# A change to a kernel

A Trainium2 kernel in raw Bass. Each change is traced through the code before it is run; then its result is given, and at the end why.

## The inputs

The reference program's inputs, by name, type and shape:

~~~text
r_bottom_output: float32 [512, 128]
ids: int32 [512, 26]
tbl_0: float32 [1250, 128]
tbl_1: float32 [1250, 128]
tbl_2: float32 [1250, 128]
tbl_3: float32 [1250, 128]
tbl_4: float32 [1000, 128]
tbl_5: float32 [1250, 128]
tbl_6: float32 [1000, 128]
tbl_7: float32 [125000, 128]
tbl_8: float32 [1000, 128]
tbl_9: float32 [1250, 128]
tbl_10: float32 [1250, 128]
tbl_11: float32 [1000, 128]
tbl_12: float32 [12500, 128]
tbl_13: float32 [12500, 128]
tbl_14: float32 [1000, 128]
tbl_15: float32 [1000, 128]
tbl_16: float32 [1000, 128]
tbl_17: float32 [1000, 128]
tbl_18: float32 [1000, 128]
tbl_19: float32 [1000, 128]
tbl_20: float32 [1250, 128]
tbl_21: float32 [12500, 128]
tbl_22: float32 [1250, 128]
tbl_23: float32 [1000, 128]
tbl_24: float32 [1000, 128]
tbl_25: float32 [1000, 128]
W_top1: float32 [479, 512]
b_top1: float32 [512]
W_top2: float32 [512, 256]
b_top2: float32 [256]
W_top3: float32 [256, 1]
~~~

## The kernel

This version passes the check below.

~~~python
from contextlib import ExitStack
import concourse.bass as bass
from concourse import mybir
P = 128
B = 512
D = 128
FIELDS = 26
FEATS = FIELDS + 1
TILES = B // P
QUAD = 32
QUADS = P // QUAD
ONEHOT = [4, 6, 8, 11, 14, 15, 16, 17, 18, 19, 23, 24]
GATHERED = [f for f in range(FIELDS) if f not in ONEHOT]
NH = len(ONEHOT)
NG = len(GATHERED)
FEATURE_OF_SLOT = [0] + [1 + f for f in ONEHOT + GATHERED]
ROWS = 1000
OH_P = 125
OH_J = ROWS // OH_P
WHOLE = OH_P // 16 * 16
HALF = OH_J * D // 2
DELTAS = FEATS // 2
PAIRS = FEATS * DELTAS
ZCH = 3
PAIR_CHUNKS = [[0], [1, 2]]
ZI = FEATS // ZCH
ZK = ZI * DELTAS
H1 = 512
H2 = 256
N1 = H1 // P
GROUP_SIZES = [[4, 4, 4, 2], [4, 4, 4, 2], [4, 4, 4, 2], [4, 4, 3, 2, 1]]
GROUPS = [[list(range(1 + NH + sum(sizes[:g]), 1 + NH + sum(sizes[:g + 1]))) for g in range(len(sizes))]
          for sizes in GROUP_SIZES]
HALVES = 2
LATE_CHUNKS = 2
PER_BANK = QUAD // HALVES
PIECES = 4
PER_PIECE = QUAD // PIECES
WEIGHT_LOADS = 8
N2 = H2 // P
RAW_BUFS = 3
SPLIT_BUFS = 3
EMB_BUFS = 3
WARM_UPS = [10, 7]
SPREAD_FIRST = 7
SPREAD_AGAIN = [0, 1, 3, 4, 7]
ALU = mybir.AluOpType
ACT = mybir.ActivationFunctionType
F32 = mybir.dt.float32
F16 = mybir.dt.float16
F32R = mybir.dt.float32r
I32 = mybir.dt.int32
U32 = mybir.dt.uint32
def work_order():
    def passes(chunks, part, spreads=()):
        out = []
        for i, j in enumerate(chunks):
            out.append(("pass", j, part))
            out += [("bcast", n) for n in spreads[i:i + 1]]
        return out
    steps = [("warm", 0), ("bcast", 0), ("warm", 1)] + \
        [("ids", 0), ("onehot", 0, 0), ("prepare", 0, 0), ("onehot", 0, 1), ("prepare", 0, 1)] + \
        [("ids", n) for n in range(1, 5)] + [("prepare", 1)] + [("ids", n) for n in range(5, SPREAD_FIRST)] + \
        passes(range(0, 4), 0, [1, 2, 3, 4]) + passes(range(0, 4), 1) + \
        passes(range(4, 8), 0, [5, 6]) + passes(range(4, 8), 1) + [("bcast", n) for n in range(7, 11)]
    between = {0: [("ids", 7), ("ids", 8)], 1: [("ids", 9), ("ids", 10), ("bottom", 0), ("bottom_out", 0)],
               2: [("bcast", 11), ("ids", 11), ("turn", 0, 0)], 3: [("turn", 0, 1)],
               5: [("turn", 0, 2)], 6: [("turn", 0, 3)],
               8: [("turn", 1, 0)], 9: [("turn", 1, 1)], 10: [("turn", 1, 2)]}
    for n in range(NH):
        if 1 <= n < NH - 1:
            steps.append(("product", n))
        if n + 1 < NH:
            steps.append(("onehot", n + 1))
        if n + 2 < NH:
            steps.append(("prepare", n + 2))
        if n < NH - 1:
            steps.append(("product_out", n))
        steps += between.get(n, [])
    return steps + [
        ("first", 0), ("first_out", 0), ("late", 0), ("gram", 0, 0), ("gram", 0, 1), ("late", 1), ("turn", 1, 3),
        ("base", 0, 1), ("gram", 0, 2), ("turn", 2, 0), ("gram", 0, 3), ("relayout", 0), ("pack", 0), ("late", 2),
        ("late", 3), ("product_out", NH - 1), ("base", 0, 0), ("pairs", 0, 0), ("turn", 2, 1), ("pairs", 0, 1),
        ("gram", 1, 0), ("gram", 1, 1), ("layer1", 0, 0), ("layer1", 0, 1), ("gram", 1, 2), ("turn", 2, 2),
        ("turn", 2, 3), ("gram", 1, 3), ("relayout", 1), ("pack", 1), ("layer2", 0), ("sum", 0), ("pairs", 1, 0),
        ("gram", 2, 0), ("pairs", 1, 1), ("base", 1, 0), ("layer1", 1, 0), ("turn", 3, 0), ("gram", 2, 1),
        ("base", 1, 1), ("gram", 2, 2), ("turn", 3, 1), ("layer1", 1, 1), ("gram", 2, 3), ("relayout", 2),
        ("pack", 2), ("layer2", 1), ("sum", 1), ("turn", 3, 2), ("base", 2, 1), ("turn", 3, 3), ("pairs", 2, 0),
        ("base", 2, 0), ("turn", 3, 4), ("pairs", 2, 1), ("gram", 3, 0), ("layer1", 2, 0), ("layer1", 2, 1),
        ("gram", 3, 1), ("gram", 3, 2), ("gram", 3, 3), ("relayout", 3), ("pack", 3), ("layer2", 2), ("sum", 2),
        ("pairs", 3, 0), ("base", 3, 0), ("base", 3, 1), ("pairs", 3, 1), ("base", 3, 2), ("layer1", 3, 0),
        ("layer1", 3, 1), ("layer2", 3), ("sum", 3), ("dot", 3)]
def dlrm_tower(nc, x, out):
    with ExitStack() as ctx:
        def sb(name, shape, dt=F32):
            return ctx.enter_context(nc.sbuf_tensor(name, shape, dt))
        def sem(name):
            return ctx.enter_context(nc.semaphore(name))
        idx = sb("idx", [P, TILES, FIELDS], I32)
        ids_int = sb("ids_int", [NH, B], I32)
        ids_row = sb("ids_row", [P, B], F16)
        pick = sb("pick", [P, NH], F16)
        ids_rel = sb("ids_rel", [P, NH, B], F16)
        emb = sb("emb", [P, EMB_BUFS, NG, D])
        bottom = sb("bottom", [P, TILES, D])
        bottom_t = sb("bottom_t", [D, B])
        feat = sb("feat", [D, B, QUAD])
        table = sb("table", [P, RAW_BUFS, OH_J * D])
        table_hi = sb("table_hi", [P, SPLIT_BUFS, OH_J * D], F32R)
        table_lo = sb("table_lo", [P, SPLIT_BUFS, OH_J * D], F32R)
        onehot = sb("onehot", [P, OH_J, B], F32R)
        minus_row = sb("minus_row", [P, 1])
        row_copy = sb("row_copy", [P, 1])
        ident = sb("ident", [P, P])
        z = sb("z", [P, FEATS + DELTAS, QUAD])
        pairs = sb("pairs", [P, ZCH, ZI, DELTAS])
        z_t = sb("z_t", [P, ZCH * P])
        w1 = sb("w1", [P, ZCH + 1, H1])
        w2 = sb("w2", [P, N1, H2])
        w3 = sb("w3", [P, N2])
        w3_rows = sb("w3_rows", [P, H2])
        b1 = sb("b1", [P, N1])
        b2 = sb("b2", [P, N2])
        b2_rows = sb("b2_rows", [P, H2])
        h1 = sb("h1", [P, N1, P])
        h2 = sb("h2", [P, N2, P])
        h2_rows = sb("h2_rows", [P, H2])
        weighted = sb("weighted", [P, H2])
        y_cols = sb("y_cols", [P, TILES - 1])
        y = sb("y", [1, P])
        turn = ctx.enter_context(nc.psum_tensor("turn", [P, 2, 512], F32))
        gps = ctx.enter_context(nc.psum_tensor("gps", [P, 2, 2, 512], F32))
        mps = ctx.enter_context(nc.psum_tensor("mps", [P, 2, 512], F32))
        idx_in = [sem(f"idx_in{i}") for i in range(2)]
        bottom_in = sem("bottom_in")
        ids_in = sem("ids_in")
        ids_row_zero = sem("ids_row_zero")
        ids_row_ready = sem("ids_row_ready")
        pick_ready = sem("pick_ready")
        ids_spread = sem("ids_spread")
        table_in = [sem(f"table_in{i}") for i in range(RAW_BUFS)]
        w_in = sem("w_in")
        gathered = [[sem(f"gathered{t}_{g}") for g in range(len(GROUPS[t]))] for t in range(TILES)]
        minus_row_ready = sem("minus_row_ready")
        ident_zero = sem("ident_zero")
        ident_ready = sem("ident_ready")
        bottom_turned = sem("bottom_turned")
        ids_ready = sem("ids_ready")
        hi_first_half = sem("hi_first_half")
        hi_ready = sem("hi_ready")
        lo_first_half = sem("lo_first_half")
        lo_ready = sem("lo_ready")
        onehot_ready = sem("onehot_ready")
        onehot_used = sem("onehot_used")
        product_done = sem("product_done")
        product_out = sem("product_out")
        first_done = sem("first_done")
        first_out = sem("first_out")
        turned = sem("turned")
        turn_free = [sem(f"turn_free{i}") for i in range(2)]
        gram_done = sem("gram_done")
        z_ready = sem("z_ready")
        z_all_ready = sem("z_all_ready")
        pairs_act = sem("pairs_act")
        pairs_dve = sem("pairs_dve")
        z_turned = sem("z_turned")
        l1_done = sem("l1_done")
        l1_third_done = sem("l1_third_done")
        h1_act = sem("h1_act")
        h1_dve = sem("h1_dve")
        l2_done = sem("l2_done")
        h2_rows_ready = sem("h2_rows_ready")
        y_cols_ready = sem("y_cols_ready")
        l2_last_done = sem("l2_last_done")
        h2_act = sem("h2_act")
        h2_dve = sem("h2_dve")
        dot_done = sem("dot_done")
        out_done = sem("out_done")
        steps = work_order()
        turn_use = {step: u for u, step in enumerate(s for s in steps if s[0] in ("bottom", "turn", "pairs", "dot"))}
        turn_count = {step: n + 1 for n, step in enumerate(s for s in steps if s[0] == "turn")}
        def groups_until(t):
            return max(n for step, n in turn_count.items() if step[1] == t)
        def l1_out(t, m):
            if t < TILES - 1:
                bank = mps[:, 1 - m // 2, :]
            else:
                bank = (gps[:, t % 2 - 1, 1, :], gps[:, t % 2 - 1, 1, :], gps[:, t % 2 - 1, 0, :], mps[:, 0, :])[m]
            return bank[:, m % 2 * P:(m % 2 + 1) * P]
        def l2_out(t, m=0):
            if t < TILES - 1:
                return mps[:, 1, 2 * P:2 * P + H2]
            return gps[:, t % 2 - 1, 1 - m, 2 * P:3 * P]
        def base_outputs(t, part):
            if t < TILES - 1:
                return (2 * part, 2 * part + 1)
            return ((0, 1), (2,), (3,))[part]
        def turn_bank(step):
            return turn_use[step] % 2
        def product_bank(n):
            return gps[:, n % 2, 0, :] if n < NH - 1 else gps[:, 1, 1, :]
        def first_bank():
            return gps[:, 1, 0, 0:P]
        def product_columns(n):
            return slice(P if n == NH - 1 else 0, B)
        def spread_bank(n):
            first = [mps[:, 0, :], mps[:, 1, :], product_bank(1), gps[:, 0, 1, :], gps[:, 1, 1, :],
                     turn[:, 0, :], turn[:, 1, :]]
            while n >= SPREAD_FIRST:
                n = SPREAD_AGAIN[n - SPREAD_FIRST]
            return first[n]
        def chunks_of(step):
            return range(OH_J // 2 * step[2], OH_J // 2 * (step[2] + 1)) if len(step) == 3 else range(OH_J)
        def gram_rows(t, rows):
            return gps[:, t % 2, :, :].rearrange("p h (r g) -> p g h r", g=QUAD)[:, 0:rows]
        def zdiag(c):
            whole = z[:, :, :]
            return bass.AP(tensor=whole.tensor, offset=whole.offset + ZI * c * (QUAD + 1) + QUAD,
                           ap=[list(whole.ap[0]), [QUAD + 1, ZI], [QUAD, DELTAS]])
        block = ctx.enter_context(nc.Block())
        @block.sync
        def _(sp):
            def buffer_free(n):
                if n >= RAW_BUFS:
                    sp.wait_ge(lo_ready, n - RAW_BUFS + 1)
            sp.dma_start(idx[:, 0, :], x["ids"][0:P, :]).then_inc(idx_in[0], 16)
            for n in range(NH):
                buffer_free(n)
                src = x[f"tbl_{ONEHOT[n]}"].rearrange("(p j) d -> p (j d)", j=OH_J)
                sp.dma_start(table[0:WHOLE, n % RAW_BUFS, :], src[0:WHOLE]).then_inc(table_in[n % RAW_BUFS], 16)
                sp.dma_start(table[WHOLE:OH_P, n % RAW_BUFS, :], src[WHOLE:OH_P]
                             ).then_inc(table_in[n % RAW_BUFS], 16)
                if n == 2:
                    sp.dma_start(bottom[:, :, :], x["r_bottom_output"].rearrange("(t p) d -> p t d", p=P)
                                 ).then_inc(bottom_in, 16)
                    sp.dma_start(idx[:, 1:TILES, :], x["ids"][P:B, :].rearrange("(t p) f -> p t f", p=P)
                                 ).then_inc(idx_in[1], 16)
            sp.dma_start(w1[:, ZCH, :], x["W1_bottom"]).then_inc(w_in, 16)
            sp.dma_start(w1[0:ZK, 0:ZCH, :], x["W1_pairs"].rearrange("(c k) n -> k c n", k=ZK)).then_inc(w_in, 16)
            sp.dma_start(w2[:, :, :], x["W_top2"].rearrange("(c k) n -> k c n", k=P)).then_inc(w_in, 16)
            sp.dma_start(w3[:, :], x["W3_cols"]).then_inc(w_in, 16)
            sp.dma_start(b1[:, :], x["b1_cols"]).then_inc(w_in, 16)
            sp.dma_start(b2[:, :], x["b2_cols"]).then_inc(w_in, 16)
            sp.dma_start(w3_rows[:, :], x["W3_row"].partition_broadcast(P)).then_inc(w_in, 16)
            sp.dma_start(b2_rows[:, :], x["b2_row"].partition_broadcast(P)).then_inc(w_in, 16)
            for t in range(TILES - 1):
                sp.wait_ge(y_cols_ready, t + 1)
                sp.dma_start(out[t * P:(t + 1) * P, :].rearrange("(r s) o -> s r o", s=QUADS), y_cols[:, t:t + 1],
                             allow_slow_non_contiguous=True).then_inc(out_done, 16)
            for bank in range(2):
                sp.wait_ge(turn_free[bank], sum(u % 2 == bank for u in turn_use.values()))
            sp.dma_start(out[(TILES - 1) * P:B, :].rearrange("b o -> o b"), y[:, :]).then_inc(out_done, 16)
            sp.wait_ge(out_done, 16 * TILES)
        @block.gpsimd
        def _(pool):
            nc.gpsimd.iota(minus_row[:, :], [[1, 1]], base=0, channel_multiplier=-OH_J,
                           allow_small_or_imprecise_dtypes=True).then_inc(minus_row_ready, 1)
            nc.gpsimd.memset(ident[:, :], 0.0).then_inc(ident_zero, 1)
            pool.wait_ge(ident_zero, 1)
            nc.gpsimd.affine_select(out=ident[:, :], in_=ident[:, :], compare_op=ALU.not_equal, fill=1.0, base=0,
                                    pattern=[[-1, P]], channel_multiplier=1).then_inc(ident_ready, 1)
            for t in range(TILES):
                if t < 2:
                    pool.wait_ge(idx_in[t], 16)
                for g, members in enumerate(GROUPS[t]):
                    if t >= EMB_BUFS:
                        read_by = [members[-1] in before for before in GROUPS[t - EMB_BUFS]].index(True)
                        pool.wait_ge(turned, turn_count[("turn", t - EMB_BUFS, read_by)])
                    for m in members:
                        f = FEATURE_OF_SLOT[m] - 1
                        nc.gpsimd.indirect_dma_start(
                            emb[:, t % EMB_BUFS, m - NH - 1, :], None, x[f"tbl_{f}"],
                            bass.IndirectOffsetOnAxis(ap=idx[:, t, f:f + 1].bitcast(U32), axis=0),
                        ).then_inc(gathered[t][g], 16)
        @block.scalar
        def _(act):
            act.dma_start(ids_int[:, :], x["ids_by_slot"]).then_inc(ids_in, 16)
            act.wait_ge(minus_row_ready, 1)
            nc.scalar.activation(row_copy[:, :], minus_row[:, :], ACT.Identity)
            act.wait_ge(ident_ready, 1)
            nc.scalar.copy(pick[:, :], ident[:, 0:NH]).then_inc(pick_ready, 1)
            for step in steps:
                kind, t = step[:2]
                if kind == "bottom_out":
                    act.wait_ge(bottom_turned, 1)
                    nc.scalar.copy(bottom_t[:, :].rearrange("d (t s r) -> d t s r", s=QUADS, r=QUAD),
                                   turn[:, 0, :].rearrange("d (t r s) -> d t s r", s=QUADS, r=QUAD))
                    nc.scalar.copy(feat[:, :, 0], turn[:, 0, :]).then_inc(turn_free[0], 1)
                elif kind == "ids":
                    act.wait_ge(ids_spread, t + 1)
                    nc.scalar.activation(ids_rel[:, t, :], spread_bank(t), ACT.Identity,
                                         bias=minus_row[:, 0:1]).then_inc(ids_ready, 1)
                elif kind == "prepare" and step[2:] != (1,):
                    act.wait_ge(table_in[t % RAW_BUFS], 32 * (t // RAW_BUFS + 1))
                    if t >= SPLIT_BUFS:
                        act.wait_ge(product_done, t - SPLIT_BUFS + 1)
                    if t == 0:
                        nc.scalar.copy(table_hi[0:OH_P, 0, 0:HALF], table[0:OH_P, 0, 0:HALF]).then_inc(hi_first_half, 1)
                    part = slice(HALF if t == 0 else 0, OH_J * D)
                    nc.scalar.copy(table_hi[0:OH_P, t % SPLIT_BUFS, part], table[0:OH_P, t % RAW_BUFS, part]
                                   ).then_inc(hi_ready, 1)
                elif kind == "first_out":
                    act.wait_ge(first_done, 1)
                    nc.scalar.copy(feat[:, 0:P, NH], first_bank()).then_inc(first_out, 1)
                elif kind == "product_out":
                    act.wait_ge(product_done, t + 1)
                    cols = product_columns(t)
                    nc.scalar.copy(feat[:, cols, 1 + t], product_bank(t)[:, cols]).then_inc(product_out, 1)
                elif kind == "turn":
                    act.wait_ge(turned, turn_count[step])
                    members = GROUPS[t][step[2]]
                    m0 = members[0]
                    nc.scalar.copy(feat[:, t * P:(t + 1) * P, m0:m0 + len(members)],
                                   turn[:, turn_bank(step), 0:len(members) * P].rearrange("d (m b) -> d b m", b=P)
                                   ).then_inc(turn_free[turn_bank(step)], 1)
                elif kind == "pack":
                    if t >= 1:
                        act.wait_ge(z_turned, 2 * t)
                    act.wait_ge(z_ready, t + 1)
                    nc.scalar.copy(pairs[:, 0, :, :], zdiag(0)).then_inc(pairs_act, 1)
                    act.wait_ge(z_all_ready, t + 1)
                    nc.scalar.copy(pairs[:, 1, :, :], zdiag(1)).then_inc(pairs_act, 1)
                elif kind == "layer1" and step[2] == 0:
                    act.wait_ge(w_in, 16 * WEIGHT_LOADS)
                    act.wait_ge(l1_done, 2 * t + 1)
                    for m in (0, 1):
                        last = nc.scalar.activation(h1[:, m, :], l1_out(t, m), ACT.Relu,
                                                    bias=b1[:, m:m + 1])
                    last.then_inc(h1_act, 1)
                elif kind == "sum" and t == TILES - 1:
                    act.wait_ge(l2_last_done, 1)
                    nc.scalar.activation(h2[:, 0, :], l2_out(t, 0), ACT.Relu, bias=b2[:, 0:1]
                                         ).then_inc(h2_act, 1)
                elif kind == "dot":
                    act.wait_ge(dot_done, 1)
                    nc.scalar.copy(y[:, :].rearrange("o (r s) -> o s r", s=QUADS),
                                   turn[0:1, turn_bank(step), 0:P].rearrange("o (s r) -> o s r", s=QUADS)
                                   ).then_inc(turn_free[turn_bank(step)], 1)
        @block.vector
        def _(dve):
            nc.vector.memset(ids_row[:, :], 0.0).then_inc(ids_row_zero, 1)
            dve.wait_ge(ids_in, 16)
            dve.wait_ge(ids_row_zero, 1)
            nc.vector.tensor_copy(ids_row[0:NH, :], ids_int[:, :]).then_inc(ids_row_ready, 1)
            for step in steps:
                kind, t = step[:2]
                if kind == "prepare" and step[2:] == (0,):
                    dve.wait_ge(hi_first_half, 1)
                    nc.vector.tensor_tensor(table_lo[0:OH_P, 0, 0:HALF], table[0:OH_P, 0, 0:HALF],
                                            table_hi[0:OH_P, 0, 0:HALF].bitcast(F32), ALU.subtract
                                            ).then_inc(lo_first_half, 1)
                elif kind == "prepare":
                    dve.wait_ge(hi_ready, t + 1)
                    part = slice(HALF if t == 0 else 0, OH_J * D)
                    nc.vector.tensor_tensor(table_lo[0:OH_P, t % SPLIT_BUFS, part], table[0:OH_P, t % RAW_BUFS, part],
                                            table_hi[0:OH_P, t % SPLIT_BUFS, part].bitcast(F32), ALU.subtract
                                            ).then_inc(lo_ready, 1)
                elif kind == "onehot":
                    dve.wait_ge(ids_ready, t + 1)
                    for j in chunks_of(step):
                        if t >= 1 and j < OH_J - 1:
                            dve.wait_ge(onehot_used, (t - 1) * (OH_J - 1) + j + 1)
                        elif t >= 1:
                            dve.wait_ge(product_done, t)
                        nc.vector.tensor_scalar(onehot[0:OH_P, j, :], ids_rel[0:OH_P, t, :], float(j), None,
                                                ALU.is_equal).then_inc(onehot_ready, 1)
                elif kind == "relayout":
                    dve.wait_ge(gram_done, t + 1)
                    if t >= 1:
                        dve.wait_ge(pairs_act, 2 * t)
                        dve.wait_ge(pairs_dve, t)
                    nc.vector.transpose(z[:, 0:FEATS, :].rearrange("p g (h r) -> p g h r", h=HALVES),
                                        gram_rows(t, FEATS)).then_inc(z_ready, 1)
                    nc.vector.transpose(z[:, FEATS:FEATS + DELTAS, :].rearrange("p g (h r) -> p g h r", h=HALVES),
                                        gram_rows(t, DELTAS)).then_inc(z_all_ready, 1)
                elif kind == "pack":
                    dve.wait_ge(z_all_ready, t + 1)
                    if t >= 1:
                        dve.wait_ge(z_turned, 2 * t)
                    nc.vector.tensor_copy(pairs[:, 2, :, :], zdiag(2)).then_inc(pairs_dve, 1)
                elif kind == "pairs":
                    if t >= 1:
                        dve.wait_ge(l1_done, 2 * t)
                    dve.wait_ge(z_turned, 2 * t + step[2] + 1)
                    chunks = PAIR_CHUNKS[step[2]]
                    nc.vector.tensor_copy(z_t[0:ZK, chunks[0] * P:(chunks[-1] + 1) * P],
                                          turn[0:ZK, turn_bank(step), 0:len(chunks) * P]
                                          ).then_inc(turn_free[turn_bank(step)], 1)
                elif kind == "layer1" and step[2] == 1:
                    dve.wait_ge(w_in, 16 * WEIGHT_LOADS)
                    for m in (2, 3):
                        if t == TILES - 1 and m == 2:
                            dve.wait_ge(l1_third_done, 1)
                        else:
                            dve.wait_ge(l1_done, 2 * t + 2)
                        nc.vector.tensor_scalar(h1[:, m, :], l1_out(t, m),
                                                b1[:, m:m + 1], 0.0, ALU.add, ALU.max).then_inc(h1_dve, 1)
                elif kind == "sum" and t < TILES - 1:
                    dve.wait_ge(l2_done, t + 1)
                    if t >= 1:
                        dve.wait_ge(y_cols_ready, t)
                    nc.vector.tensor_tensor(h2_rows[:, :], l2_out(t), b2_rows[:, :], ALU.add).then_inc(h2_rows_ready, 1)
                    dve.wait_ge(h2_rows_ready, t + 1)
                    nc.vector.scalar_tensor_tensor(out=weighted[:, :], in0=h2_rows[:, :], scalar=0.0,
                                                   in1=w3_rows[:, :], op0=ALU.max, op1=ALU.mult,
                                                   accum_out=y_cols[:, t:t + 1]).then_inc(y_cols_ready, 1)
                elif kind == "sum":
                    dve.wait_ge(l2_last_done, 2)
                    nc.vector.tensor_scalar(h2[:, 1, :], l2_out(t, 1), b2[:, 1:2], 0.0,
                                            ALU.add, ALU.max).then_inc(h2_dve, 1)
        @block.tensor
        def _(pe):
            def turn_bank_free(step):
                u = turn_use[step]
                if u >= 2:
                    pe.wait_ge(turn_free[u % 2], u // 2)
                return u % 2
            def turn_result_read(step):
                pe.wait_ge(turn_free[turn_use[step] % 2], turn_use[step] // 2 + 1)
            for step in steps:
                kind, t = step[:2]
                if kind == "warm":
                    pe.wait_ge(ident_ready, 1)
                    for _ in range(WARM_UPS[t]):
                        nc.tensor.transpose(turn[:, 1, 0:P], ident[:, :], ident[:, :])
                elif kind == "bcast":
                    if t == 0:
                        pe.wait_ge(pick_ready, 1)
                        pe.wait_ge(ids_row_ready, 1)
                    if t >= SPREAD_FIRST:
                        pe.wait_ge(ids_ready, SPREAD_AGAIN[t - SPREAD_FIRST] + 1)
                    nc.tensor.matmul(spread_bank(t), pick[:, t:t + 1].to_broadcast([P, P]), ids_row[:, :],
                                     start=True, stop=True).then_inc(ids_spread, 1)
                elif kind == "bottom":
                    pe.wait_ge(bottom_in, 16)
                    pe.wait_ge(ids_ready, SPREAD_FIRST)
                    for tile in range(TILES):
                        last = nc.tensor.transpose(turn[:, 0, tile * P:(tile + 1) * P], bottom[:, tile, :],
                                                   ident[:, :])
                    last.then_inc(bottom_turned, 1)
                elif kind == "pass":
                    j, part = step[1:]
                    if part == 0:
                        if j == 0:
                            pe.wait_ge(hi_first_half, 1)
                        elif j == OH_J // 2:
                            pe.wait_ge(hi_ready, 1)
                        pe.wait_ge(onehot_ready, j + 1)
                    elif j == 0:
                        pe.wait_ge(lo_first_half, 1)
                    elif j == OH_J // 2:
                        pe.wait_ge(lo_ready, 1)
                    mm = nc.tensor.matmul(product_bank(0), (table_hi, table_lo)[part][0:OH_P, 0, j * D:(j + 1) * D],
                                          onehot[0:OH_P, j, :], start=(j == 0 and part == 0),
                                          stop=(j == OH_J - 1 and part == 1))
                    if part == 1:
                        mm.then_inc(onehot_used if j < OH_J - 1 else product_done, 1)
                elif kind == "product":
                    if t >= 2:
                        pe.wait_ge(product_out, t - 1)
                    else:
                        pe.wait_ge(ids_ready, 3)
                    pe.wait_ge(hi_ready, t + 1)
                    for j in range(OH_J):
                        for part in (0, 1):
                            if part == 1 and j == 0:
                                pe.wait_ge(lo_ready, t + 1)
                            if part == 0:
                                pe.wait_ge(onehot_ready, t * OH_J + j + 1)
                            mm = nc.tensor.matmul(product_bank(t),
                                                  (table_hi, table_lo)[part][0:OH_P, t % SPLIT_BUFS, j * D:(j + 1) * D],
                                                  onehot[0:OH_P, j, :], start=(j == 0 and part == 0),
                                                  stop=(j == OH_J - 1 and part == 1))
                            if part == 1:
                                mm.then_inc(onehot_used if j < OH_J - 1 else product_done, 1)
                elif kind == "first":
                    n = NH - 1
                    pe.wait_ge(product_out, n - 1)
                    pe.wait_ge(hi_ready, NH)
                    pe.wait_ge(lo_ready, NH)
                    for j in range(OH_J):
                        pe.wait_ge(onehot_ready, n * OH_J + j + 1)
                        for part in (0, 1):
                            mm = nc.tensor.matmul(first_bank(),
                                                  (table_hi, table_lo)[part][0:OH_P, n % SPLIT_BUFS, j * D:(j + 1) * D],
                                                  onehot[0:OH_P, j, 0:P], start=(j == 0 and part == 0),
                                                  stop=(j == OH_J - 1 and part == 1))
                    mm.then_inc(first_done, 1)
                elif kind == "late":
                    n = NH - 1
                    cols = product_columns(n)
                    for j in range(LATE_CHUNKS * t, LATE_CHUNKS * (t + 1)):
                        for part in (0, 1):
                            mm = nc.tensor.matmul(product_bank(n)[:, cols],
                                                  (table_hi, table_lo)[part][0:OH_P, n % SPLIT_BUFS, j * D:(j + 1) * D],
                                                  onehot[0:OH_P, j, cols], start=(j == 0 and part == 0),
                                                  stop=(j == OH_J - 1 and part == 1), skip_group_check=True)
                        mm.then_inc(onehot_used if j < OH_J - 1 else product_done, 1)
                elif kind == "turn":
                    g = step[2]
                    bank = turn_bank_free(step)
                    pe.wait_ge(gathered[t][g], 16 * len(GROUPS[t][g]))
                    for i, m in enumerate(GROUPS[t][g]):
                        last = nc.tensor.transpose(turn[:, bank, i * P:(i + 1) * P], emb[:, t % EMB_BUFS, m - NH - 1, :],
                                                   ident[:, :])
                    last.then_inc(turned, 1)
                elif kind == "gram":
                    piece = step[2]
                    c, first = divmod(piece * PER_PIECE, PER_BANK)
                    if piece == 0:
                        for step_before in list(turn_count)[groups_until(t) - 2:groups_until(t)]:
                            turn_result_read(step_before)
                    if piece == 0 and t == 0:
                        pe.wait_ge(product_out, NH - 1)
                        pe.wait_ge(first_out, 1)
                    if piece == 0 and t == 1:
                        pe.wait_ge(product_out, NH)
                    if piece == 0 and t >= 2:
                        pe.wait_ge(z_all_ready, t - 1)
                    for i in range(first, first + PER_PIECE):
                        for s in range(QUADS):
                            b = t * P + (c * PER_BANK + i) * QUADS + s
                            last = nc.tensor.matmul(gps[QUAD * s:QUAD * s + FEATS, t % 2, c,
                                                        i * QUAD:i * QUAD + FEATS],
                                                    feat[:, b, 0:FEATS], feat[:, b, 0:FEATS], start=True, stop=True)
                    if piece == PIECES - 1:
                        last.then_inc(gram_done, 1)
                elif kind == "base":
                    half = step[2]
                    if t == 0:
                        pe.wait_ge(w_in, 16 * WEIGHT_LOADS)
                    elif t == TILES - 1 and half < 2:
                        pe.wait_ge(z_all_ready, t)
                    elif t < TILES - 1 and half == 0:
                        pe.wait_ge(h2_rows_ready, t)
                    else:
                        pe.wait_ge(h1_dve, 2 * t)
                    for m in base_outputs(t, half):
                        nc.tensor.matmul(l1_out(t, m), w1[:, ZCH, m * P:(m + 1) * P], bottom_t[:, t * P:(t + 1) * P],
                                         start=(m == base_outputs(t, half)[0]), stop=False,
                                         skip_group_check=True)
                elif kind == "pairs":
                    bank = turn_bank_free(step)
                    pe.wait_ge(pairs_act, 2 * t + step[2] + 1)
                    if step[2] == 1:
                        pe.wait_ge(pairs_dve, t + 1)
                    for i, c in enumerate(PAIR_CHUNKS[step[2]]):
                        last = nc.tensor.transpose(turn[0:ZK, bank, i * P:(i + 1) * P],
                                                   pairs[:, c, :, :].rearrange("p i d -> p (i d)"), ident[:, :])
                    last.then_inc(z_turned, 1)
                elif kind == "layer1":
                    turn_result_read(("pairs", t, 0))
                    for part in range(len(PAIR_CHUNKS)):
                        if part == 1:
                            turn_result_read(("pairs", t, 1))
                        for m in (2 * step[2], 2 * step[2] + 1):
                            for c in PAIR_CHUNKS[part]:
                                last = nc.tensor.matmul(l1_out(t, m), w1[0:ZK, c, m * P:(m + 1) * P],
                                                        z_t[0:ZK, c * P:(c + 1) * P],
                                                        start=False, stop=(c == ZCH - 1), skip_group_check=True)
                            if t == TILES - 1 and m == 2 and part == 1:
                                last.then_inc(l1_third_done, 1)
                    last.then_inc(l1_done, 1)
                elif kind == "layer2" and t < TILES - 1:
                    pe.wait_ge(h1_act, t + 1)
                    for c in range(N1):
                        if c >= 2:
                            pe.wait_ge(h1_dve, 2 * t + c - 1)
                        last = nc.tensor.matmul(l2_out(t), h1[:, c, :], w2[:, c, :], start=(c == 0),
                                                stop=(c == N1 - 1), skip_group_check=True)
                    last.then_inc(l2_done, 1)
                elif kind == "layer2":
                    pe.wait_ge(h1_act, t + 1)
                    for m in range(N2):
                        for c in range(N1):
                            if m == 0 and c >= 2:
                                pe.wait_ge(h1_dve, 2 * t + c - 1)
                            last = nc.tensor.matmul(l2_out(t, m), w2[:, c, m * P:(m + 1) * P], h1[:, c, :],
                                                    start=(c == 0), stop=(c == N1 - 1), skip_group_check=True)
                        last.then_inc(l2_last_done, 1)
                elif kind == "dot":
                    bank = turn_bank_free(step)
                    for m in range(N2):
                        pe.wait_ge((h2_act, h2_dve)[m], 1)
                        last = nc.tensor.matmul(turn[0:1, bank, 0:P], w3[:, m:m + 1], h2[:, m, :], start=(m == 0),
                                                stop=(m == N2 - 1))
                    last.then_inc(dot_done, 1)
def pair_rows():
    rows = []
    for i in range(FEATS):
        for delta in range(1, DELTAS + 1):
            a, b = sorted((FEATURE_OF_SLOT[i], FEATURE_OF_SLOT[(i + delta) % FEATS]))
            rows.append(a * FEATS - a * (a + 1) // 2 + b - a - 1)
    return rows
def kernel(**inputs):
    import numpy as np
    import concourse.bacc as bacc
    from concourse.bass_utils import run_bass_kernel_spmd
    given = {name: np.asarray(a) for name, a in inputs.items()}
    w1 = given["W_top1"]
    sent = {name: given[name] for name in ["r_bottom_output", "ids", "W_top2"] + [f"tbl_{f}" for f in range(FIELDS)]}
    sent["ids_by_slot"] = given["ids"].T[ONEHOT]
    sent["W1_pairs"] = w1[pair_rows()]
    sent["W1_bottom"] = w1[PAIRS:]
    sent["b1_cols"] = given["b_top1"].reshape(N1, P).T
    sent["b2_cols"] = given["b_top2"].reshape(N2, P).T
    sent["W3_cols"] = given["W_top3"].reshape(N2, P).T
    sent["b2_row"] = given["b_top2"].reshape(1, H2)
    sent["W3_row"] = given["W_top3"].reshape(1, H2)
    nc = bacc.Bacc("TRN2", target_bir_lowering=False, num_devices=1)
    arrays, args = {}, {}
    for name, a in sent.items():
        a = np.ascontiguousarray(a)
        arrays[f"in_{name}_dram"] = a
        args[name] = nc.dram_tensor(f"in_{name}_dram", a.shape, mybir.dt.from_np(a.dtype), kind="ExternalInput").ap()
    out = nc.dram_tensor("out_0_dram", (B, 1), F32, kind="ExternalOutput").ap()
    dlrm_tower(nc, args, out)
    r = run_bass_kernel_spmd(nc, [arrays], core_ids=[0])
    return r.results[0]["out_0_dram"]
~~~

## The check

Each version is built for the chip and then run in the instruction-level simulator with its race detector on. The run must end, and the outputs must be finite and agree with the reference within bounds. A version can fail by a data race, a semaphore race, a deadlock, NaN or inf, wrong values, a read of memory that it has not written, or a refusal by the build. The simulator fills memory that was never written with NaN and refuses most reads of bytes that still belong to an earlier tile. The race detector takes semaphore waits and drains, with what follows from them, as order. Queue order serves between TensorE's matmuls and transposes, except in the row-tile case below; on another engine it does not order a compute instruction's write after an earlier compute instruction's read, whatever the distance. It also counts as data races, when nothing orders them, two engines on one PSUM bank and 32-partition quadrant, reads included; two matmuls from different row tiles of one tiling mode into one bank and quadrant; and two Pool instructions in which different Q7 cores both read or both write the same 16 partitions, the cores being counted from each operand's start partition. A wait on an engine's compute instruction covers its earlier compute instructions. Most reads of SBUF or PSUM bytes last written under another tensor's name are refused, padding included.

## Change 1, to the kernel above

~~~diff
--- before.py
+++ after.py
@@ -42,8 +42,8 @@
 SPLIT_BUFS = 3
 EMB_BUFS = 3
 WARM_UPS = [10, 7]
-SPREAD_FIRST = 7
-SPREAD_AGAIN = [0, 1, 3, 4, 7]
+SPREADS = 4
+ROW_LOADS = [range(4, 8), range(8, 12)]
 ALU = mybir.AluOpType
 ACT = mybir.ActivationFunctionType
 F32 = mybir.dt.float32
@@ -60,11 +60,10 @@
         return out
     steps = [("warm", 0), ("bcast", 0), ("warm", 1)] + \
         [("ids", 0), ("onehot", 0, 0), ("prepare", 0, 0), ("onehot", 0, 1), ("prepare", 0, 1)] + \
-        [("ids", n) for n in range(1, 5)] + [("prepare", 1)] + [("ids", n) for n in range(5, SPREAD_FIRST)] + \
-        passes(range(0, 4), 0, [1, 2, 3, 4]) + passes(range(0, 4), 1) + \
-        passes(range(4, 8), 0, [5, 6]) + passes(range(4, 8), 1) + [("bcast", n) for n in range(7, 11)]
-    between = {0: [("ids", 7), ("ids", 8)], 1: [("ids", 9), ("ids", 10), ("bottom", 0), ("bottom_out", 0)],
-               2: [("bcast", 11), ("ids", 11), ("turn", 0, 0)], 3: [("turn", 0, 1)],
+        [("ids", 1), ("prepare", 1), ("ids", 2), ("ids", 3)] + \
+        passes(range(0, 4), 0, [1, 2, 3]) + passes(range(0, 4), 1) + \
+        passes(range(4, 8), 0) + passes(range(4, 8), 1)
+    between = {1: [("bottom", 0), ("bottom_out", 0)], 2: [("turn", 0, 0)], 3: [("turn", 0, 1)],
                5: [("turn", 0, 2)], 6: [("turn", 0, 3)],
                8: [("turn", 1, 0)], 9: [("turn", 1, 1)], 10: [("turn", 1, 2)]}
     for n in range(NH):
@@ -96,11 +95,12 @@
             return ctx.enter_context(nc.sbuf_tensor(name, shape, dt))
         def sem(name):
             return ctx.enter_context(nc.semaphore(name))
+        ids_dram = nc.dram_tensor("ids_f16_dram", (NH, B), F16).ap()
         idx = sb("idx", [P, TILES, FIELDS], I32)
         ids_int = sb("ids_int", [NH, B], I32)
         ids_row = sb("ids_row", [P, B], F16)
         pick = sb("pick", [P, NH], F16)
-        ids_rel = sb("ids_rel", [P, NH, B], F16)
+        ids_all = sb("ids_all", [P, NH, B], F16)
         emb = sb("emb", [P, EMB_BUFS, NG, D])
         bottom = sb("bottom", [P, TILES, D])
         bottom_t = sb("bottom_t", [D, B])
@@ -109,7 +109,7 @@
         table_hi = sb("table_hi", [P, SPLIT_BUFS, OH_J * D], F32R)
         table_lo = sb("table_lo", [P, SPLIT_BUFS, OH_J * D], F32R)
         onehot = sb("onehot", [P, OH_J, B], F32R)
-        minus_row = sb("minus_row", [P, 1])
+        row_ids = sb("row_ids", [P, OH_J])
         row_copy = sb("row_copy", [P, 1])
         ident = sb("ident", [P, P])
         z = sb("z", [P, FEATS + DELTAS, QUAD])
@@ -134,6 +134,7 @@
         idx_in = [sem(f"idx_in{i}") for i in range(2)]
         bottom_in = sem("bottom_in")
         ids_in = sem("ids_in")
+        ids_out = sem("ids_out")
         ids_row_zero = sem("ids_row_zero")
         ids_row_ready = sem("ids_row_ready")
         pick_ready = sem("pick_ready")
@@ -141,7 +142,8 @@
         table_in = [sem(f"table_in{i}") for i in range(RAW_BUFS)]
         w_in = sem("w_in")
         gathered = [[sem(f"gathered{t}_{g}") for g in range(len(GROUPS[t]))] for t in range(TILES)]
-        minus_row_ready = sem("minus_row_ready")
+        row_ids_ready = sem("row_ids_ready")
+        ids_all_in = [sem(f"ids_all_in{i}") for i in range(len(ROW_LOADS))]
         ident_zero = sem("ident_zero")
         ident_ready = sem("ident_ready")
         bottom_turned = sem("bottom_turned")
@@ -204,11 +206,7 @@
         def product_columns(n):
             return slice(P if n == NH - 1 else 0, B)
         def spread_bank(n):
-            first = [mps[:, 0, :], mps[:, 1, :], product_bank(1), gps[:, 0, 1, :], gps[:, 1, 1, :],
-                     turn[:, 0, :], turn[:, 1, :]]
-            while n >= SPREAD_FIRST:
-                n = SPREAD_AGAIN[n - SPREAD_FIRST]
-            return first[n]
+            return (mps[:, 0, :], mps[:, 1, :], gps[:, 0, 1, :], gps[:, 1, 1, :])[n]
         def chunks_of(step):
             return range(OH_J // 2 * step[2], OH_J // 2 * (step[2] + 1)) if len(step) == 3 else range(OH_J)
         def gram_rows(t, rows):
@@ -231,6 +229,13 @@
                 sp.dma_start(table[WHOLE:OH_P, n % RAW_BUFS, :], src[WHOLE:OH_P]
                              ).then_inc(table_in[n % RAW_BUFS], 16)
                 if n == 2:
+                    sp.wait_ge(ids_row_ready, 1)
+                    sp.dma_start(ids_dram, ids_row[0:NH, :]).then_inc(ids_out, 16)
+                    sp.wait_ge(ids_out, 16)
+                    for i, rows in enumerate(ROW_LOADS):
+                        sp.dma_start(ids_all[:, rows[0]:rows[-1] + 1, :],
+                                     ids_dram[rows[0]:rows[-1] + 1, :].partition_broadcast(P)
+                                     ).then_inc(ids_all_in[i], 16)
                     sp.dma_start(bottom[:, :, :], x["r_bottom_output"].rearrange("(t p) d -> p t d", p=P)
                                  ).then_inc(bottom_in, 16)
                     sp.dma_start(idx[:, 1:TILES, :], x["ids"][P:B, :].rearrange("(t p) f -> p t f", p=P)
@@ -253,8 +258,8 @@
             sp.wait_ge(out_done, 16 * TILES)
         @block.gpsimd
         def _(pool):
-            nc.gpsimd.iota(minus_row[:, :], [[1, 1]], base=0, channel_multiplier=-OH_J,
-                           allow_small_or_imprecise_dtypes=True).then_inc(minus_row_ready, 1)
+            nc.gpsimd.iota(row_ids[:, :], [[1, OH_J]], base=0, channel_multiplier=OH_J,
+                           allow_small_or_imprecise_dtypes=True).then_inc(row_ids_ready, 1)
             nc.gpsimd.memset(ident[:, :], 0.0).then_inc(ident_zero, 1)
             pool.wait_ge(ident_zero, 1)
             nc.gpsimd.affine_select(out=ident[:, :], in_=ident[:, :], compare_op=ALU.not_equal, fill=1.0, base=0,
@@ -275,8 +280,8 @@
         @block.scalar
         def _(act):
             act.dma_start(ids_int[:, :], x["ids_by_slot"]).then_inc(ids_in, 16)
-            act.wait_ge(minus_row_ready, 1)
-            nc.scalar.activation(row_copy[:, :], minus_row[:, :], ACT.Identity)
+            act.wait_ge(row_ids_ready, 1)
+            nc.scalar.activation(row_copy[:, :], row_ids[:, 0:1], ACT.Identity)
             act.wait_ge(ident_ready, 1)
             nc.scalar.copy(pick[:, :], ident[:, 0:NH]).then_inc(pick_ready, 1)
             for step in steps:
@@ -288,8 +293,7 @@
                     nc.scalar.copy(feat[:, :, 0], turn[:, 0, :]).then_inc(turn_free[0], 1)
                 elif kind == "ids":
                     act.wait_ge(ids_spread, t + 1)
-                    nc.scalar.activation(ids_rel[:, t, :], spread_bank(t), ACT.Identity,
-                                         bias=minus_row[:, 0:1]).then_inc(ids_ready, 1)
+                    nc.scalar.activation(ids_all[:, t, :], spread_bank(t), ACT.Identity).then_inc(ids_ready, 1)
                 elif kind == "prepare" and step[2:] != (1,):
                     act.wait_ge(table_in[t % RAW_BUFS], 32 * (t // RAW_BUFS + 1))
                     if t >= SPLIT_BUFS:
@@ -339,6 +343,7 @@
         @block.vector
         def _(dve):
             nc.vector.memset(ids_row[:, :], 0.0).then_inc(ids_row_zero, 1)
+            dve.wait_ge(row_ids_ready, 1)
             dve.wait_ge(ids_in, 16)
             dve.wait_ge(ids_row_zero, 1)
             nc.vector.tensor_copy(ids_row[0:NH, :], ids_int[:, :]).then_inc(ids_row_ready, 1)
@@ -356,13 +361,16 @@
                                             table_hi[0:OH_P, t % SPLIT_BUFS, part].bitcast(F32), ALU.subtract
                                             ).then_inc(lo_ready, 1)
                 elif kind == "onehot":
-                    dve.wait_ge(ids_ready, t + 1)
+                    if t < SPREADS:
+                        dve.wait_ge(ids_ready, t + 1)
+                    else:
+                        dve.wait_ge(ids_all_in[[t in rows for rows in ROW_LOADS].index(True)], 16)
                     for j in chunks_of(step):
                         if t >= 1 and j < OH_J - 1:
                             dve.wait_ge(onehot_used, (t - 1) * (OH_J - 1) + j + 1)
                         elif t >= 1:
                             dve.wait_ge(product_done, t)
-                        nc.vector.tensor_scalar(onehot[0:OH_P, j, :], ids_rel[0:OH_P, t, :], float(j), None,
+                        nc.vector.tensor_scalar(onehot[0:OH_P, j, :], ids_all[0:OH_P, t, :], row_ids[0:OH_P, j:j + 1], None,
                                                 ALU.is_equal).then_inc(onehot_ready, 1)
                 elif kind == "relayout":
                     dve.wait_ge(gram_done, t + 1)
@@ -427,13 +435,10 @@
                     if t == 0:
                         pe.wait_ge(pick_ready, 1)
                         pe.wait_ge(ids_row_ready, 1)
-                    if t >= SPREAD_FIRST:
-                        pe.wait_ge(ids_ready, SPREAD_AGAIN[t - SPREAD_FIRST] + 1)
                     nc.tensor.matmul(spread_bank(t), pick[:, t:t + 1].to_broadcast([P, P]), ids_row[:, :],
                                      start=True, stop=True).then_inc(ids_spread, 1)
                 elif kind == "bottom":
                     pe.wait_ge(bottom_in, 16)
-                    pe.wait_ge(ids_ready, SPREAD_FIRST)
                     for tile in range(TILES):
                         last = nc.tensor.transpose(turn[:, 0, tile * P:(tile + 1) * P], bottom[:, tile, :],
                                                    ident[:, :])
@@ -458,8 +463,6 @@
                 elif kind == "product":
                     if t >= 2:
                         pe.wait_ge(product_out, t - 1)
-                    else:
-                        pe.wait_ge(ids_ready, 3)
                     pe.wait_ge(hi_ready, t + 1)
                     for j in range(OH_J):
                         for part in (0, 1):
~~~

### Trace

1. Diff inventory.
- Constants: `SPREAD_FIRST` and `SPREAD_AGAIN` go. `SPREADS = 4` and `ROW_LOADS` (4..7, 8..11) come in.
- `work_order`: bcast and ids steps shrink to 0..3.
- Buffers: DRAM `ids_dram` [12,512] fp16; `ids_rel` becomes `ids_all`; `minus_row` [P,1] becomes `row_ids` [P,8].
- Semaphores: `ids_out`, `row_ids_ready` and `ids_all_in[2]` are added; `minus_row_ready` goes.
- `spread_bank`: four banks.
- SP: the DRAM round trip at n == 2.
- Pool: a new iota pattern.
- ACT: the ids step has no bias.
- DVE: a new first wait, a split wait and a pointer scalar for the one-hot.
- PE: three `ids_ready` waits are removed.

2. Are the new steps complete? `passes(range(0, 4), 0, [1, 2, 3])` puts bcast 1, 2, 3 after passes 0, 1, 2; with bcast 0 that makes four. `ids` 0..3 are all listed. ids step t waits `ids_spread` >= t+1, at most 4, and there are four increments. `between` holds no bcast or ids step any more, so `spread_bank(n)` is indexed only by 0..3.

3. Does the one-hot keep its meaning? The table view is `(p j) d -> p (j d)` with j=8, so partition p, chunk j holds row 8p+j. The iota has base 0, step 1, count 8 and channel multiplier 8, giving 8p+j: p=0 gives 0..7, p=124 gives 992..999. The old form tested id-8p == j; the new one tests id == 8p+j, which is the same predicate. Ids up to 999 are exact in fp16, and `pick` is a 0/1 column, so the broadcast matmul is exact. The iota reaches 1023 on p=127, exact in fp32.

4. Is the new scalar legal? `row_ids[0:OH_P, j:j+1]` is a fp32 [125,1] SBUF operand starting at partition 0, as are the input and output. The Trainium skill's VectorE page allows a [P,1] operand at its own dtype. DVE waits `row_ids_ready` before its first one-hot, and the iota increments it. ACT waits for it too before `row_copy`. Both are covered.

5. SP round trip. Loads for n=0, 1, 2 go out, then `sp.wait_ge(ids_row_ready, 1)`. That increment sits on the `tensor_copy` into `ids_row[0:NH]`, which itself waits for the memset. The DMA writes all 12x512 elements of `ids_dram`, and `wait_ge(ids_out, 16)` precedes the two loads. The DMA page of the Trainium skill says same-queue DMAs are not ordered and the full completion count is; the full 16 is used here. Nothing rewrites `ids_row` or `ids_dram`.

6. Shapes of the loads. The destination `ids_all[:, 4:8, :]` is [128,4,512]. The source `ids_dram[4:8, :].partition_broadcast(P)` is [4,512] with a partition dim of step 0 in front, if the helper prepends. The existing uses take a (1,H2) source into [P,H2], which does not settle whether a leading 4 is kept. The helper's body is not printed, so a small build risk stays. The natural reading gives [128,4,512]. The destination's dim 0 is the partition and each element is named once.

7. Who writes `ids_all` before each read? Slots 0..3: ACT, with `ids_ready` 1..4, and DVE waits t+1. Slots 4..7: `ids_all_in[0]` at 16; t=4 picks index 0. Slots 8..11: `ids_all_in[1]`; t=8 and t=11 pick index 1. Each semaphore receives one DMA only, so no other increment can meet the wait. ACT and the DMAs write disjoint bytes.

8. Could the SP wait close a cycle? `ids_row_ready` needs Pool's iota, ACT's ids DMA and the DVE memset, none of which needs SP past table 2. SP then reaches n=3 and waits `lo_ready` 1, from prepare (0,1), which uses table 0, already loaded. DVE at onehot 4 waits on a DMA issued before table 3. No cycle.

9. Start-up order. ACT: ids 0, both halves of table 0, ids 1 (needs bcast 1, after pass 0), prepare 1, ids 2, ids 3. PE pass 0 needs `hi_first_half` and `onehot_ready` 1; DVE needs `ids_ready` 1 only. PE passes 4..7 need `hi_ready` 1, already behind ACT before ids 1. DVE prepare 1 needs `hi_ready` 2, which needs bcast 1 on PE; pass 0 was fed by onehot (0,0) beforehand. Part 1 needs `lo_first_half` and `lo_ready` 1, both earlier on DVE than prepare 1. Progress holds.

10. PSUM after the removed waits. Spread banks are mps0, mps1, gps[0,1] and gps[1,1].
- Product 1 writes gps[1,0], no longer a spread bank, so the dropped `ids_ready` 3 guards nothing.
- Bottom writes turn[:,0], untouched before; turn 1 held only PE warm-ups, and queue order serves there.
- Late writes gps[1,1], last read by ACT at ids 3. PE's `first` step waits `product_out` 10, whose ACT copies follow ids 3, so that read is covered.
- Gram 0 writes gps[0,1], and base (0,1) writes mps0, both after `product_out` 11. mps1 is written later still.
- Bcast 2 and 3 run while product 0's group is open in gps[0,0]; another bank is another zero region.

11. Did the dropped waits order anything else? `table_hi` reuse keeps `product_done`; `table_lo` follows through `hi_ready`. The one-hot rewrite keeps `onehot_used` and `product_done`: for t=4, j=0 it waits 22, being 3·7+1, the first increment of product 3; j=7 waits `product_done` 4. `feat` reads keep `product_out`, `first_out` and `turn_free`. The turn rotation still has bottom as use 0 and turn (0,0) as use 1, neither needing a free bank.

12. Space: `row_ids` adds 28 bytes per partition and `ids_all` is the old size. The sum is about 189,000 of about 212,800 bytes, so there is room.

13. Weighing: no unordered pair, cycle or wrong value was found. The riskiest new access is the DVE read of `ids_all` slots 4..11, closed by `dve.wait_ge(ids_all_in[...], 16)` behind `sp.wait_ge(ids_out, 16)`. What remains is the builder's treatment of the four-row broadcast source and of the internal DRAM tensor declared without a kind. The forecast is a pass.

Verdict before the run: it passes the check (chance of passing: 88 in 100).

### Result

The version passed the check.

## Why change 1 passed

A near version read memory that it had not written, or went out of bounds:

~~~text
RuntimeError: Attempt to read data for psum tensor gps (id: 2) accessed memory that's partially uninitialized
~~~

From that version to this one:

~~~diff
--- before.py
+++ after.py
@@ -43,6 +43,6 @@
 EMB_BUFS = 3
 WARM_UPS = [10, 7]
-SPREADS = 3
-ROW_LOADS = [range(3, 7), range(7, 12)]
+SPREADS = 4
+ROW_LOADS = [range(4, 8), range(8, 12)]
 ALU = mybir.AluOpType
 ACT = mybir.ActivationFunctionType
@@ -61,6 +61,6 @@
     steps = [("warm", 0), ("bcast", 0), ("warm", 1)] + \
         [("ids", 0), ("onehot", 0, 0), ("prepare", 0, 0), ("onehot", 0, 1), ("prepare", 0, 1)] + \
-        [("ids", 1), ("prepare", 1), ("ids", 2)] + \
-        passes(range(0, 4), 0, [1, 2]) + passes(range(0, 4), 1) + \
+        [("ids", 1), ("prepare", 1), ("ids", 2), ("ids", 3)] + \
+        passes(range(0, 4), 0, [1, 2, 3]) + passes(range(0, 4), 1) + \
         passes(range(4, 8), 0) + passes(range(4, 8), 1)
     between = {1: [("bottom", 0), ("bottom_out", 0)], 2: [("turn", 0, 0)], 3: [("turn", 0, 1)],
@@ -207,5 +207,5 @@
             return slice(P if n == NH - 1 else 0, B)
         def spread_bank(n):
-            return (mps[:, 0, :], mps[:, 1, :], gps[:, 0, 1, :])[n]
+            return (mps[:, 0, :], mps[:, 1, :], gps[:, 0, 1, :], gps[:, 1, 1, :])[n]
         def chunks_of(step):
             return range(OH_J // 2 * step[2], OH_J // 2 * (step[2] + 1)) if len(step) == 3 else range(OH_J)
~~~

The place that could most easily have broken is the padding of PSUM bank `gps[:, 1, 1, :]`. Gram matmuls write 27 of 32 partitions per quadrant (`QUAD * s:QUAD * s + FEATS`), but the relayout transpose reads `gram_rows(t, FEATS)` on all 128. Partitions 27–31 of each quadrant must have been written earlier.

For tile 0, product 0 and spread 2 fill both banks. For tile 1, product 1 fills `gps[:, 1, 0, :]`. The last product writes `gps[:, 1, 1, :]` only through `slice(P if n == NH - 1 else 0, B)`, columns 128–511; columns 0–127 of its product go to `first_bank()`. Here spread 3, 128 partitions by 512 columns, supplies them through `gps[:, 1, 1, :])[n]` and the bcast in `[1, 2, 3]`.

The near version had three spread banks and `[1, 2]`, so the padding partitions of that bank's columns 0–127 were never written. Its message, partially uninitialized `gps`, fits the read at `relayout` 1; the instruction is likely, as none is named. In the original kernel, entry 4 of `first` wrote this bank.

The deciding rule is the checker's: most reads of memory never written are refused, the relayout transpose's among them. By the code, `zdiag` takes only columns 0–26 of `z`, so the padding reaches no result; a chip run was not run.

The trace in hindsight. No step decided this risk. Step 10 lists gps[1,1] as a spread bank but tests only ordering on it; neither it nor step 11 asks what initialises the partitions that the gram leaves unwritten and the transpose reads. Step 13 names the `ids_all` read as riskiest, while the near version fails on `gps`. The recounts hold: 3·7+1 = 22, row 8·124+7 = 999, about 188,800 bytes of SBUF. Step 6 rested on the unprinted body of `partition_broadcast`; the pass settles that the build takes the four-row source and the DRAM tensor without a kind, and that the simulator's values agree.

To carry over. When a change removes or moves early full-bank PSUM writes, check whether a later full-partition read, such as a 32×32 transpose of narrower matmul outputs, relied on them to fill its padding, column range by column range.
